# A change to a kernel

A Trainium2 kernel in raw Bass for eight cores. Each change is traced through the code before it is run; then its result is given, and at the end why.

## The inputs

From the reference program:

~~~python
kernel_name = 'mk_seq_preln_d1_jaxref_2048_1f938b'
def setup_inputs(seed: int = 0):
    np.random.seed(seed)
    _w = jnp.asarray
    def _L0_attn_setup():
        import jax, jax.numpy as jnp
        import numpy as np
        B, S, HIDDEN, H = (4, 4096, 2048, 16)
        HD = HIDDEN // H
        def apply_rope(x, inv_freq):
            seq_len = x.shape[1]
            t = jnp.arange(seq_len, dtype=jnp.float32)[:, None]
            angle = t * inv_freq[None, :]
            sin = jnp.sin(angle)[None, :, None, :]
            cos = jnp.cos(angle)[None, :, None, :]
            x1, x2 = (x[..., ::2], x[..., 1::2])
            return jnp.concatenate([x1 * cos - x2 * sin, x1 * sin + x2 * cos], axis=-1)
        key = jax.random.key(seed)
        ks = jax.random.split(key, 5)
        x = jax.random.normal(ks[0], (B, S, HIDDEN), dtype=jnp.float32)
        scale = 1.0 / np.sqrt(HIDDEN)
        wq = jax.random.normal(ks[1], (HIDDEN, HIDDEN), dtype=jnp.float32) * scale
        wk = jax.random.normal(ks[2], (HIDDEN, HIDDEN), dtype=jnp.float32) * scale
        wv = jax.random.normal(ks[3], (HIDDEN, HIDDEN), dtype=jnp.float32) * scale
        wo = jax.random.normal(ks[4], (HIDDEN, HIDDEN), dtype=jnp.float32) * scale
        inv_freq = (1.0 / 10000.0 ** (np.arange(0, HD, 2, dtype=np.float32) / HD)).astype(np.float32)
        inv_freq = jnp.asarray(inv_freq)
        return {'x': x, 'wq': wq, 'wk': wk, 'wv': wv, 'wo': wo, 'inv_freq': inv_freq}
    _L0_attn_in = _L0_attn_setup()
    def _L0_ffn_setup():
        import jax, jax.numpy as jnp
        import numpy as np
        ZERO_POINT = 128.0
        def _dequant(wq, scale):
            return (wq.astype(jnp.float32) - ZERO_POINT) * scale[:, None]
        key = jax.random.key(seed)
        ks = jax.random.split(key, 7)
        H, I = (2048, 8192)
        B, S = (2, 2048)
        hidden_state = jax.random.normal(ks[0], (B, S, H), dtype=jnp.float32)
        gate_w = jax.random.randint(ks[1], (I, H), 0, 256, dtype=jnp.int32)
        up_w = jax.random.randint(ks[2], (I, H), 0, 256, dtype=jnp.int32)
        down_w = jax.random.randint(ks[3], (H, I), 0, 256, dtype=jnp.int32)
        gate_scale = jax.random.uniform(ks[4], (I,), dtype=jnp.float32) * 0.02
        up_scale = jax.random.uniform(ks[5], (I,), dtype=jnp.float32) * 0.02
        down_scale = jax.random.uniform(ks[6], (H,), dtype=jnp.float32) * 0.02
        return {'hidden_state': hidden_state, 'gate_w': gate_w, 'gate_scale': gate_scale, 'up_w': up_w, 'up_scale': up_scale, 'down_w': down_w, 'down_scale': down_scale}
    _L0_ffn_in = _L0_ffn_setup()
    _d = {
        "L0_attn_x": _L0_attn_in["x"],
        "L0_attn_wq": _L0_attn_in["wq"],
        "L0_attn_wk": _L0_attn_in["wk"],
        "L0_attn_wv": _L0_attn_in["wv"],
        "L0_attn_wo": _L0_attn_in["wo"],
        "L0_attn_inv_freq": _L0_attn_in["inv_freq"],
        "L0_ffn_gate_w": _L0_ffn_in["gate_w"],
        "L0_ffn_gate_scale": _L0_ffn_in["gate_scale"],
        "L0_ffn_up_w": _L0_ffn_in["up_w"],
        "L0_ffn_up_scale": _L0_ffn_in["up_scale"],
        "L0_ffn_down_w": _L0_ffn_in["down_w"],
        "L0_ffn_down_scale": _L0_ffn_in["down_scale"],
    }
    _x0 = _d["L0_attn_x"]
    _d["L0_attn_x"] = jax.random.normal(jax.random.fold_in(jax.random.key(seed), 1), (1, 16384, 2048), dtype=_x0.dtype)
    del _x0
    return _d
~~~

## The kernel

This version passes the check below. Parts that the changes do not touch are left out, as marked.

~~~python
import contextlib
import numpy as np
import concourse.bass as bass
import concourse.mybir as mybir
import concourse.bass_utils as _bass_utils
from concourse.bass_utils import run_bass_kernel_spmd
_orig_run_command = _bass_utils.run_command
def _run_command_ldw(cmd, *args, **kwargs):
    cmd = ["--enable-ldw-opt=true" if c == "--enable-ldw-opt=false" else c
           for c in cmd]
    return _orig_run_command(cmd, *args, **kwargs)
_bass_utils.run_command = _run_command_ldw
F32 = mybir.dt.float32
BF16 = mybir.dt.bfloat16
U8 = mybir.dt.uint8
AF = mybir.ActivationFunctionType
ALU = mybir.AluOpType
AXX = mybir.AxisListType.X
S_OWN = 2048
D = 2048
H = 16
HD = 128
FI = 8192
NT = S_OWN // 128
NQ = S_OWN // 32
NIT = FI // 128
NPAIR = NIT // 2
NU = 2 * NPAIR + 2
INV_SQRT_HD = float(1.0 / np.sqrt(np.float32(HD)))
LN_EPS = 1e-5
MASK_NEG = -1e30
P0 = 16512
R0 = P0 + 3072
R1 = R0 + 65536
R2 = R1 + 65536
R3 = R2 + 32768
R4 = R3 + 12288
R5 = R4 + 24576
def proj_group(n):
    if n < 24:
        return n % 2, n // 2, 0
    if n < 32:
        return (n - 24) // 4, 12 + (n - 24) % 4, 0
    if n < 64:
        return 2 + (n - 32) // 16, (n - 32) % 16, 0
    m = n - 64
    return 4 + m // 16, (m % 16) // 4, m % 4
def quad_end(w):
    return (28, 32, 48, 64)[w] if w < 4 else 64 + 16 * (w - 3)
def x_tile(x_own, t):
    return x_own[t * 128:(t + 1) * 128, :].rearrange("(r k) f -> k r f", r=16)
def step_groups(t):
    if t == 0:
        return ()
    if t <= 12:
        return (2 * t - 2, 2 * t - 1)
    return (24 + t - 13,)
CHUNKS = (1, 2, 3, 4, 5, 6, 7, 0)
def unit(v):
    if v < 2:
        return 0, v, (0,)
    if v < NU - 2:
        return v // 2, v % 2, (0, 1)
    return 0, v % 2, (1,)
def sum_slot_free(sn):
    return (sn - 8) // 5, (0, 2, 4, 5, 6)[(sn - 8) % 5]
def down_by_dve(j):
    f, q, jj = j // 56, j % 56 // 8, j % 8
    before = (0, 1, 1, 2, 2, 3, 4)[q] * 8
    return 40 * f + before + (jj + 1 if q not in (1, 3) else 0)
def down_by_act(j):
    f, q, jj = j // 56, j % 56 // 8, j % 8
    before = (0, 0, 1, 1, 2, 2, 2)[q] * 8
    return 16 * f + before + (jj + 1 if q in (1, 3) else 0)
def stage_count(u):
    return sum(64 if v < 16 else 16 for v in range(u % 3, u + 1, 3))
def build():
    nc = bass.Bass("TRN2", target_bir_lowering=False)
    inp = lambda name, shape, dt: nc.dram_tensor(name, shape, dt, kind="ExternalInput").ap()
    x_own = inp("x_own", [S_OWN, D], F32)
    wv_t = inp("wv_t", [4, 128, 8192], F32)
    wk_t = inp("wk_t", [4, 128, 8192], F32)
    wq_t = inp("wq_t", [4, 128, 8192], F32)
    woT = inp("woT", [D, D], F32)
    gu_t = inp("gu_t", [NIT, 128, 4096], U8)
    wd_t = inp("wd_t", [32, 128, 4096], U8)
    gscale = inp("gscale", [128, NIT], F32)
    uscale = inp("uscale", [128, NIT], F32)
    dscale = inp("dscale", [128, D], F32)
    invf = inp("invf", [128, 64], F32)
    ident_bf = inp("ident_bf", [128, 128], BF16)
    mask_bf = inp("mask_bf", [128, 512], BF16)
    out_rows = nc.dram_tensor("out_rows", [S_OWN, D], F32, kind="ExternalOutput").ap()
    q_sc = nc.dram_tensor("q_sc", [NT, 128, 2048], BF16)
    k_sc = nc.dram_tensor("k_sc", [NT, 128, 2048], BF16)
    vg_sc = nc.dram_tensor("vg_sc", [NT, 128, 2048], BF16)
    y1_sc = nc.dram_tensor("y1_sc", [S_OWN, D], F32)
    a_sc = [nc.dram_tensor(f"a_sc{i}", [7, 8, 128, 2048], BF16) for i in range(2)]
    with contextlib.ExitStack() as ctx:
        sem = lambda name: ctx.enter_context(nc.semaphore(name))
        sem_n = lambda name, n: [sem(f"{name}{i}") for i in range(n)]
        at = lambda name, shape, dt, off: nc.alloc_sbuf_tensor_at(name, shape, dt, offset=off)
        s_ident = sem("s_ident")
        s_mask = sem("s_mask")
        s_const = sem("s_const")
        s_x = sem_n("s_x", 2)
        s_w = sem_n("s_w", 2)
        s_wo = sem("s_wo")
        s_stg = sem_n("s_stg", 3)
        s_at = sem_n("s_at", 2)
        s_av = sem_n("s_av", 2)
        s_xr = sem_n("s_xr", 2)
        s_y1s = sem_n("s_y1s", 2)
        s_gu = sem_n("s_gu", 2)
        s_hst = sem_n("s_hst", 2)
        s_uq = sem_n("s_uq", 16)
        s_ar = sem_n("s_ar", 4)
        s_dsc = sem("s_dsc")
        s_y1b = sem_n("s_y1b", 4)
        s_os = sem_n("s_os", 4)
        s_eps = sem("s_eps")
        s_bn = sem("s_bn")
        s_ag = sem("s_ag")
        s_ln = sem("s_ln")
        s_nm = sem("s_nm")
        s_app = sem("s_app")
        s_tp = sem("s_tp")
        s_tea = sem("s_tea")
        s_ted = sem("s_ted")
        s_pmm = sem("s_pmm")
        s_pev = sem("s_pev")
        s_qk = sem("s_qk")
        s_max = sem("s_max")
        s_exp = sem("s_exp")
        s_rden = sem("s_rden")
        s_norm = sem("s_norm")
        s_ptr = sem("s_ptr")
        s_pte = sem("s_pte")
        s_pv = sem("s_pv")
        s_oev = sem("s_oev")
        s_ymm = sem("s_ymm")
        s_yadd = sem("s_yadd")
        s_xv = sem("s_xv")
        s_xp = sem("s_xp")
        s_wv = sem("s_wv")
        s_wa = sem("s_wa")
        s_p = sem_n("s_p", 2)
        s_cp = sem_n("s_cp", 2)
        s_c21 = sem_n("s_c21", 2)
        s_y = sem_n("s_y", 2)
        s_c12 = sem_n("s_c12", 2)
        s_z = sem_n("s_z", 2)
        s_c22a = sem_n("s_c22a", 2)
        s_c11a = sem_n("s_c11a", 2)
        s_c22 = sem_n("s_c22", 2)
        s_c11 = sem_n("s_c11", 2)
        s_sg = sem_n("s_sg", 2)
        s_h = sem_n("s_h", 2)
        s_hc = sem_n("s_hc", 2)
        s_bv = sem("s_bv")
        s_ba = sem("s_ba")
        s_dj = sem("s_dj")
        s_dm = sem("s_dm")
        s_eva = sem("s_eva")
        s_evv = sem("s_evv")
        s_dd = sem("s_dd")
        s_om = sem("s_om")
        s_oa = sem("s_oa")
        s_o11 = sem("s_o11")
        s_os11 = sem("s_os11")
        ident = at("ident", [128, 128], BF16, P0)
        mask = at("mask", [128, 512], BF16, P0 + 256)
        gsc = at("gsc", [128, NIT], F32, P0 + 1280)
        usc = at("usc", [128, NIT], F32, P0 + 1536)
        invf_s = at("invf_s", [128, 64], F32, P0 + 1792)
        eps = at("eps", [128, 1], F32, P0 + 2048)
        bn6 = [at(f"bn6_{i}", [128, 24], F32, P0 + 2112 + 96 * i) for i in range(2)]
        mv = [at(f"mv{i}", [128, 2], F32, P0 + 2304 + 32 * i) for i in range(2)]
        lnv = [at(f"lnv{i}", [128, 1], F32, P0 + 2368 + 32 * i) for i in range(2)]
        rstd = [at(f"rstd{i}", [128, 1], F32, P0 + 2432 + 32 * i) for i in range(2)]
        negmr = [at(f"negmr{i}", [128, 1], F32, P0 + 2496 + 32 * i) for i in range(2)]
        nmx = [at(f"nmx{i}", [128, 4], F32, P0 + 2560 + 32 * i) for i in range(2)]
        den = [at(f"den{i}", [128, 4], F32, P0 + 2624 + 32 * i) for i in range(2)]
        rden = [at(f"rden{i}", [128, 4], F32, P0 + 2688 + 32 * i) for i in range(2)]
        wo = at("wo", [128, 16 * D], BF16, R0)
        xnT = at("xnT", [128, 16 * S_OWN], BF16, R1)
        pw = [at(f"pw{i}", [128, 8192], BF16, R2 + 16384 * i) for i in range(2)]
        stg = [at(f"stg{i}", [128, 2048], BF16, R3 + 4096 * i) for i in range(3)]
        xrow = [at(f"xrow{i}", [128, D], F32, R4 + 8192 * i) for i in range(2)]
        xn = [at(f"xn{i}", [128, D], BF16, R4 + 16384 + 4096 * i) for i in range(2)]
        qt = [at(f"qt{i}", [128, 2048], BF16, R4 + 12288 * i) for i in range(2)]
        kt = [at(f"kt{i}", [128, 2048], BF16, R4 + 12288 * i + 4096) for i in range(2)]
        vt = [at(f"vt{i}", [128, 2048], BF16, R4 + 12288 * i + 8192) for i in range(2)]
        aT = [at(f"aT{i}", [128, 2048], BF16, R2 + 4096 * i) for i in range(2)]
        pf = [at(f"pf{i}", [128, 512], F32, R2 + 8192 + 2048 * i) for i in range(2)]
        pb = [at(f"pb{i}", [128, 512], BF16, R2 + 12288 + 1024 * i) for i in range(2)]
        pT = [at(f"pT{i}", [128, 512], BF16, R2 + 14336 + 1024 * i) for i in range(2)]
        xr = [at(f"xr{i}", [128, D], F32, R2 + 16384 + 8192 * i) for i in range(2)]
        xn2 = [at(f"xn2_{i}", [128, D], BF16, R3 + 4096 * i) for i in range(2)]
        x2q = [[[at(f"x2q{b}{i}{k}", [128, 4096], BF16, R1 + 8192 * (4 * b + 2 * i + k))
                 for k in range(2)] for i in range(2)] for b in range(2)]
        x2s1 = [at(f"x2s1_{b}", [128, 4096], BF16, (R5, R0)[b]) for b in range(2)]
        x2s2 = [at(f"x2s2_{b}", [128, 4096], BF16, (R4, R0 + 8192)[b]) for b in range(2)]
        x2s5 = [at(f"x2s5_{b}", [128, 4096], BF16, (R4 + 12288, R0 + 16384)[b])
                for b in range(2)]
        gu8 = [at(f"gu8_{i}", [128, 4096], U8, (R3 + 8192, R2)[i]) for i in range(2)]
        wq_at = ((R4 + 10240, R4 + 20480, R4 + 8192, R4 + 22528),
                 (R2 + 4096, R2 + 6144, R2 + 8192, R2 + 10240))
        wq = [[at(f"wq{i}{k}", [128, 1024], BF16, wq_at[i][k]) for k in range(4)]
              for i in range(2)]
        ws_at = (R2 + 12288, R2 + 16384, R0 + 57344, R0 + 61440)
        ws = [at(f"ws{i}", [128, 1024], BF16, ws_at[i // 2] + 2048 * (i % 2)) for i in range(8)]
        m4, c21g, m3, y = ([at(f"{name}_{b}", [128, 512], F32,
                               R0 + 24576 + 4096 * i + 2048 * b) for b in range(2)]
                           for i, name in enumerate(("m4", "c21g", "m3", "yg")))
        sg = [[at(f"sg{b}{i}", [128, 512], F32, R0 + 40960 + 2048 * (4 * b + i))
               for i in range(4)] for b in range(2)]
        hx = [at(f"hx{b}", [128, 7 * 512], BF16, (R2 + 20480, R3)[b]) for b in range(2)]
        h12 = [at(f"h12_{b}", [128, 512], BF16, R2 + 27648 + 2048 * b) for b in range(2)]
        h21 = [at(f"h21_{b}", [128, 512], BF16, R2 + 28672 + 2048 * b) for b in range(2)]
        uq_at = (R1 + 16384, R0, R1, R0 + 16384)
        uq = [at(f"uq{i}", [128, 16384], U8, uq_at[i]) for i in range(4)]
        har_at = (R4 + 12288, R1 + 57344, R1 + 32768, R1 + 49152)
        har = [at(f"har{i}", [128, 4096], BF16, har_at[i]) for i in range(4)]
        wdb_at = (R4, R4 + 4096, R5, R5 + 4096)
        wdb = [at(f"wdb{i}", [128, 2048], BF16, wdb_at[i]) for i in range(4)]
        fe = at("fe", [128, 8 * 512], F32, R0 + 32768)
        c21 = at("c21", [128, 8 * 512], F32, R0 + 49152)
        c12 = at("c12", [128, 8 * 512], F32, R2)
        ot = [at(f"ot{i}", [128, 512], F32, R2 + 16384 + 2048 * i) for i in range(4)]
        y1b = [at(f"y1b{i}", [128, 512], F32, R2 + 24576 + 2048 * i) for i in range(4)]
        dsc = at("dsc", [128, D], F32, R3)
        ps = ctx.enter_context(nc.psum_tensor("ps", [128, 8 * 512], F32))
# ... lines 234 to 236 left out
        def bc_ap(t, offset, dims):
            return bass.AP(tensor=t, offset=offset,
                           ap=[[t.ap().ap[0][0], 128]] + [list(d) for d in dims])
        def wait_units_stored(e, u):
            for v in (u - 2, u - 1, u):
                e.wait_ge(s_stg[v % 3], stage_count(v))
        def x2_place(t, k):
            return x2q[t // 8][t % 8 // 4][k].ap().rearrange(
                "p (c s) -> p c s", c=8)[:, :, t % 4 * 128:(t % 4 + 1) * 128]
        def out_quarter(o):
            i = o % 32
            return (21, i) if i < 8 else (12, i - 8) if i < 16 else ((22, 11)[i % 2], (i - 16) // 2)
        def out_place(o):
            quarter, tt = out_quarter(o)
            tile = (tt // 4) * 8 + (4 if quarter > 20 else 0) + tt % 4
            col = (quarter % 2 == 0) * 1024 + o // 32 * 512
            return slice(tile * 128, (tile + 1) * 128), slice(col, col + 512)
        def out_chunk(o):
            quarter, tt = out_quarter(o)
            return o // 32 * 56 + {21: 16, 12: 32, 22: 48, 11: 48}[quarter] + tt
        def out_tile(o):
            quarter, tt = out_quarter(o)
            return o // 32 * 24 + {21: 0, 12: 8, 22: 16}[quarter] + tt
        block = ctx.enter_context(nc.Block())
        @block.sync
        def _(e):
            e.dma_start(out=xrow[0][:], in_=x_tile(x_own, 0)).then_inc(s_x[0], 16)
            e.dma_start(out=ident[:], in_=ident_bf).then_inc(s_ident, 16)
            e.dma_start(out=xrow[1][:], in_=x_tile(x_own, 1)).then_inc(s_x[1], 16)
            e.dma_start(out=mask[:], in_=mask_bf).then_inc(s_mask, 16)
            e.dma_start(out=gsc[:], in_=gscale).then_inc(s_const, 16)
            e.dma_start(out=usc[:], in_=uscale).then_inc(s_const, 16)
            e.dma_start(out=invf_s[:], in_=invf).then_inc(s_const, 16)
            def store_v(n):
                w, t, _ = proj_group(n)
                u = n // 4
                e.wait_ge(s_pev, n + 1)
                e.dma_start(
                    out=vg_sc.ap()[t][w * 32:(w + 1) * 32, :].rearrange(
                        "(h k) (r d) -> (k r) h d", h=4, r=16),
                    in_=stg[u % 3][:, (n % 4) * 512:(n % 4 + 1) * 512].rearrange(
                        "p (h d) -> p h d", h=4)).then_inc(s_stg[u % 3], 16)
            for t in range(NT):
                if t + 2 < NT:
                    e.wait_ge(s_app, t + 1)
                    e.dma_start(out=xrow[t % 2][:],
                                in_=x_tile(x_own, t + 2)).then_inc(s_x[t % 2], 16)
                if t >= 1:
                    for n in step_groups(t - 1):
                        store_v(n)
            for n in range(step_groups(NT - 1)[0], 64):
                store_v(n)
            def load_qk(i):
                if i >= 2:
                    e.wait_ge(s_qk, 4 * (i - 1))
                if i % 4 == 0:
                    wait_units_stored(e, 44 + i // 4)
                e.dma_start(out=qt[i % 2][:], in_=q_sc.ap()[i]).then_inc(s_at[i % 2], 16)
                e.dma_start(out=kt[i % 2][:], in_=k_sc.ap()[i]).then_inc(s_at[i % 2], 16)
            def load_v(i):
                if i >= 2:
                    e.wait_ge(s_pv, 4 * (i - 1))
                e.dma_start(out=vt[i % 2][:], in_=vg_sc.ap()[i]).then_inc(s_av[i % 2], 16)
            for u in range(16, 48):
                w, tb, _ = proj_group(4 * u)
                dst, fq = (k_sc, w - 4) if w < 8 else (q_sc, w - 8)
                e.wait_ge(s_pev, 4 * u + 4)
                e.dma_start(
                    out=dst.ap()[tb * 4:tb * 4 + 4, :, fq * 512:(fq + 1) * 512].rearrange(
                        "i d f -> d i f"),
                    in_=stg[u % 3].ap().rearrange("d (i f) -> d i f", i=4)).then_inc(
                    s_stg[u % 3], 16)
                if u == 44:
                    e.wait_ge(s_tp, NT)
                    for i in range(2):
                        load_qk(i)
                        load_v(i)
            e.wait_ge(s_pmm, 192)
            e.dma_start(out=xr[0][:], in_=x_own[0:128, :]).then_inc(s_xr[0], 16)
            e.dma_start(out=xr[1][:], in_=x_own[128:256, :]).then_inc(s_xr[1], 16)
            wait_units_stored(e, 47)
            e.dma_start(out=gu8[0][:], in_=gu_t[0]).then_inc(s_gu[0], 16)
            for i in range(2, NT):
                load_qk(i)
                load_v(i)
                if i >= 3:
                    t = i - 1
                    e.wait_ge(s_app, NT + t - 1)
                    e.wait_ge(s_y1s[t % 2], 16 * (t // 2))
                    e.dma_start(out=xr[t % 2][:],
                                in_=x_own[t * 128:(t + 1) * 128, :]).then_inc(s_xr[t % 2], 16)
            e.wait_ge(s_app, 2 * NT - 2)
            e.wait_ge(s_y1s[1], 16 * 7)
            e.dma_start(out=xr[1][:], in_=x_own[(NT - 1) * 128:NT * 128, :]).then_inc(s_xr[1], 16)
            def load_gu(v):
                pair, mat, _ = unit(v)
                if v >= 2:
                    e.wait_ge(s_wa, 4 * (v - 1))
                e.dma_start(out=gu8[v % 2][:], in_=gu_t[2 * pair + mat]).then_inc(
                    s_gu[v % 2], 16)
            def store_h(b, pair, ku):
                e.wait_ge(s_hc[b], 5 * (ku + 1))
                e.dma_start(
                    out=a_sc[b].ap()[:, pair // 4, :,
                                     pair % 4 * 512:(pair % 4 + 1) * 512].rearrange(
                        "m p s -> p m s"),
                    in_=hx[b].ap().rearrange("p (m s) -> p m s", m=7)).then_inc(s_hst[b], 16)
            def load_bytes(quarter, hh, f):
                e.dma_start(out=uq[quarter][:, hh * 4096:(hh + 1) * 4096],
                            in_=wd_t[(f * 4 + quarter) * 4 + hh]).then_inc(
                    s_uq[quarter * 4 + hh], 16)
            def load_h(j):
                m, c = j % 56 // 8, CHUNKS[j % 8]
                for b in range(2):
                    e.dma_start(out=har[j % 4][:, b * 2048:(b + 1) * 2048],
                                in_=a_sc[b].ap()[m, c]).then_inc(s_ar[j % 4], 16)
            def store_11(f, tt):
                rows, cols = out_place(32 * f + 17 + 2 * tt)
                e.wait_ge(s_o11, 8 * f + tt + 1)
                e.dma_start(out=out_rows[rows, cols],
                            in_=c12[:, tt * 512:(tt + 1) * 512]).then_inc(s_os11, 16)
            def wait_chunk_done(j):
                if j % 8 == 7:
                    e.wait_ge(s_dm, (j // 8 + 1) * 8)
                else:
                    e.wait_ge(s_dj, j // 8 * 7 + j % 8 + 1)
# ... lines 363 to 395 left out
                    load_bytes(1, j, 0)
                    load_bytes(3, j, 0)
                if j == 4:
                    e.wait_ge(s_y1s[0], 16 * 8)
                    e.wait_ge(s_y1s[1], 16 * 8)
                    e.dma_start(out=dsc[:], in_=dscale).then_inc(s_dsc, 16)
                if 40 <= j < 56 and j % 2 == 1:
                    hh = j % 8 // 2
                    e.wait_ge(s_bv, down_by_dve(j))
                    for quarter in ((0, 1) if j < 48 else (2, 3)):
                        load_bytes(quarter, hh, 1)
                for o in range(64):
                    if out_chunk(o) == j + 2:
                        if o >= 4:
                            e.wait_ge(s_oa, o - 3)
                        rows, cols = out_place(o)
                        e.dma_start(out=y1b[o % 4][:], in_=y1_sc.ap()[rows, cols]).then_inc(
                            s_y1b[o % 4], 16)
                    if out_chunk(o) == j - 1 and out_quarter(o)[0] != 11:
                        rows, cols = out_place(o)
                        e.wait_ge(s_oa, o + 1)
                        e.dma_start(out=out_rows[rows, cols],
                                    in_=ot[out_tile(o) % 4][:]).then_inc(
                            s_os[out_tile(o) % 4], 16)
                if 57 <= j < 65:
                    store_11(0, j - 57)
            rows, cols = out_place(62)
            e.wait_ge(s_oa, 63)
            e.dma_start(out=out_rows[rows, cols], in_=ot[47 % 4][:]).then_inc(s_os[47 % 4], 16)
            for tt in range(8):
                store_11(1, tt)
            for i in range(4):
                e.wait_ge(s_os[i], 16 * 12)
            e.wait_ge(s_os11, 16 * 16)
        @block.gpsimd
        def _(e):
            for w in range(12):
                src = (wv_t, wk_t, wq_t)[w // 4][w % 4]
                if w >= 2:
                    e.wait_ge(s_pmm, quad_end(w - 2))
                for i in range(4):
                    e.dma_start(out=pw[w % 2][:, i * 2048:(i + 1) * 2048],
                                in_=src[:, i * 2048:(i + 1) * 2048]).then_inc(s_w[w % 2], 16)
                if 2 <= w < 10:
                    for c in (2 * w - 4, 2 * w - 3):
                        e.dma_start(out=wo[:, c * D:(c + 1) * D],
                                    in_=woT[c * 128:(c + 1) * 128, :]).then_inc(s_wo, 16)
            e.wait_ge(s_tea, NT + 8)
            e.wait_ge(s_ted, NT + 8)
            piece = [slice(i * 512, (i + 1) * 512) for i in range(8)]
            for i in piece:
                e.tensor_tensor(x2s1[0][:, i], x2q[0][0][0][:, i], x2q[0][1][1][:, i],
                                ALU.add).then_inc(s_xp, 1)
            e.wait_ge(s_ymm, NQ)
            e.wait_ge(s_tea, NT + 12)
            e.wait_ge(s_ted, NT + 12)
            for i in piece:
                e.tensor_tensor(x2s5[1][:, i], x2q[1][0][0][:, i], x2q[1][0][1][:, i],
                                ALU.add).then_inc(s_xp, 1)
            e.wait_ge(s_tea, 2 * NT)
            e.wait_ge(s_ted, 2 * NT)
            for i in piece:
                e.tensor_tensor(x2s1[1][:, i], x2q[1][0][0][:, i], x2q[1][1][1][:, i],
                                ALU.add).then_inc(s_xp, 1)
            for f in range(2):
                for tt in range(8):
                    sl = slice(tt * 512, (tt + 1) * 512)
                    e.wait_ge(s_eva, 16 * f + 8 + tt + 1)
                    e.wait_ge(s_evv, 40 * f + tt + 1)
                    e.tensor_tensor(fe[:, sl], fe[:, sl], c12[:, sl], ALU.add).then_inc(s_dd, 1)
                for part in range(2):
                    c = (c21, c12)[part]
                    for tt in range(8):
                        sl = slice(tt * 512, (tt + 1) * 512)
                        e.wait_ge(s_evv, 40 * f + 16 + tt + 1)
                        e.wait_ge(s_om, 32 * f + 8 * part + tt + 1)
                        e.tensor_tensor(c[:, sl], fe[:, sl], c[:, sl],
                                        ALU.subtract).then_inc(s_dd, 1)
                for tt in range(8):
                    sl = slice(tt * 512, (tt + 1) * 512)
                    e.wait_ge(s_evv, 40 * f + 32 + tt + 1)
                    e.wait_ge(s_oa, 32 * f + 17 + 2 * tt + 1)
                    e.tensor_tensor(c12[:, sl], c12[:, sl], fe[:, sl], ALU.add).then_inc(s_o11, 1)
        @block.vector
        def _(e):
            e.memset(eps[:], LN_EPS).then_inc(s_eps, 1)
            def ln_stats(u):
                e.wait_ge(s_bn, u + 1)
                e.bn_aggr(mv[u % 2][:], bn6[u % 2][:]).then_inc(s_ag, 1)
            def ln_negmr(u):
                e.wait_ge(s_ln, 2 * u + 2)
                e.tensor_scalar(negmr[u % 2][:], mv[u % 2][:, 0:1], rstd[u % 2][:], -1.0,
                                ALU.mult, ALU.mult).then_inc(s_nm, 1)
            def ln_tile(t):
                e.wait_ge(s_x[t % 2], 16 * (t // 2 + 1))
                for i in range(4):
                    ins = e.bn_stats(bn6[t % 2][:, 6 * i:6 * i + 6],
                                     xrow[t % 2][:, 512 * i:512 * (i + 1)])
                ins.then_inc(s_bn, 1)
                ln_stats(t)
            ln_tile(0)
            ln_negmr(0)
            for t in range(NT):
                if t + 1 < NT:
                    ln_tile(t + 1)
                e.wait_ge(s_tp, t + 1)
                e.tensor_copy(
                    xnT.ap().rearrange("p (c s) -> p c s",
                                       c=16)[:, 0:8, t * 128:(t + 1) * 128],
                    bank_bf(2 * (t % 2)).rearrange("p (c s) -> p c s", c=8)).then_inc(
                    s_ted, 1)
                if t + 1 < NT:
                    ln_negmr(t + 1)
            def make_sum(sn):
                v, i = sn // 5, sn % 5
                left, right, op = ((2, 0, ALU.subtract), (1, 3, ALU.subtract), (0, 3, ALU.add),
                                   (0, 1, ALU.add), (2, 3, ALU.add))[i]
                e.wait_ge(s_wa, 4 * v + (2, 4, 4, 3, 4)[i])
                if sn >= 8:
                    before, p = sum_slot_free(sn)
                    for b in unit(before)[2]:
                        e.wait_ge(s_p[b], 7 * (before - 2 * b) + p + 1)
                e.tensor_tensor(ws[sn % 8][:], wq[v % 2][left][:], wq[v % 2][right][:],
                                op).then_inc(s_wv, 1)
            def make_down(j):
                f, q, jj = j // 56, j % 56 // 8, j % 8
                if q in (1, 3):
                    return
                i, k = ((2, 0), None, (1, 3), None, (0, 3), (0, 1), (2, 3))[q]
                e.wait_ge(s_uq[i * 4 + jj // 2], 16 * (f + 1))
                e.wait_ge(s_uq[k * 4 + jj // 2], 16 * (f + 1))
                if j >= 4:
                    if (j - 4) % 8 == 7:
                        e.wait_ge(s_dm, ((j - 4) // 8 + 1) * 8)
                    else:
                        e.wait_ge(s_dj, (j - 4) // 8 * 7 + (j - 4) % 8 + 1)
# ... lines 532 to 735 left out
            def output(o):
                f = o // 32
                quarter, tt = out_quarter(o)
                _, cols = out_place(o)
                sl = slice(tt * 512, (tt + 1) * 512)
                dst = c12[:, sl]
                if quarter != 11:
                    r = out_tile(o)
                    dst = ot[r % 4][:]
                    e.wait_ge(s_evv, 40 * f + {21: 0, 12: 8, 22: 24}[quarter] + tt + 1)
                    if r >= 4:
                        e.wait_ge(s_os[r % 4], 16 * (r // 4))
                    else:
                        e.wait_ge(s_hst[0], 16 * 32)
                        e.wait_ge(s_dsc, 16)
                else:
                    e.wait_ge(s_dd, 24 * f + 16 + tt + 1)
                src = (c21 if quarter > 20 else c12)[:, sl]
                e.tensor_tensor(dst, src, dsc[:, cols], ALU.mult).then_inc(s_om, 1)
                e.wait_ge(s_om, o + 1)
                e.wait_ge(s_y1b[o % 4], 16 * (o // 4 + 1))
                e.tensor_tensor(dst, dst, y1b[o % 4][:], ALU.add).then_inc(s_oa, 1)
            for j in range(112):
                f, q, jj = j // 56, j % 56 // 8, j % 8
                if q == 2:
                    output(f * 32 + jj)
                if q == 4:
                    output(f * 32 + 8 + jj)
                if q == 6:
                    output(f * 32 + 16 + 2 * jj)
                    output(f * 32 + 17 + 2 * jj)
                if j + 3 < 112:
                    make_down(j + 3)
                if jj == 7 and q in (1, 3, 4, 5, 6):
                    for tt in range(8):
                        eviction(f, q, tt)
        @block.tensor
        def _(e):
            def proj(n):
                w, t, j = proj_group(n)
                e.wait_ge(s_w[w % 2], 64 * (w // 2 + 1))
                if n >= 4:
                    e.wait_ge(s_pev, n - 3)
                for c in range(16):
                    if n < 64:
                        lhsT = xnT[:, c * S_OWN + t * 128:c * S_OWN + (t + 1) * 128]
                        rhs = pw[w % 2][:, c * 512:(c + 1) * 512]
                    else:
                        lhsT = pw[w % 2][:, j * 2048 + c * 128:j * 2048 + (c + 1) * 128]
                        rhs = xnT[:, c * S_OWN + t * 512:c * S_OWN + (t + 1) * 512]
                    ins = e.matmul(bank(4 + n % 4), lhsT, rhs, start=(c == 0),
                                   stop=(c == 15))
                ins.then_inc(s_pmm, 1)
            e.wait_ge(s_ident, 16)
            for t in range(NT):
                if t >= 2:
                    e.wait_ge(s_tea, t - 1)
                    e.wait_ge(s_ted, t - 1)
                e.wait_ge(s_app, t + 1)
                for c in range(16):
                    ins = e.transpose(
                        bank_bf(2 * (t % 2) + c // 8)[:, (c % 8) * 128:(c % 8 + 1) * 128],
                        xn[t % 2][:, c * 128:(c + 1) * 128], ident[:])
                ins.then_inc(s_tp, 1)
                for n in step_groups(t):
                    e.wait_ge(s_tea, t)
                    e.wait_ge(s_ted, t)
                    proj(n)
            e.wait_ge(s_tea, NT)
            e.wait_ge(s_ted, NT)
            for n in range(step_groups(NT - 1)[0] + 1, 192):
                proj(n)
            def second_ln_transposes(t, first_bank):
                if t >= 1:
                    e.wait_ge(s_tea, NT + t)
                    e.wait_ge(s_ted, NT + t)
                e.wait_ge(s_app, NT + t + 1)
                for c in range(16):
                    ins = e.transpose(
                        bank_bf(first_bank + c // 8)[:, (c % 8) * 128:(c % 8 + 1) * 128],
                        xn2[t % 2][:, c * 128:(c + 1) * 128], ident[:])
                ins.then_inc(s_tp, 1)
            e.wait_ge(s_mask, 16)
            e.wait_ge(s_pev, 192)
            e.wait_ge(s_wo, 16 * 16)
            for n in range(NQ + 7):
                if n < NQ:
                    i, a = n // 4, (n // 4) % 2
                    if n % 4 == 0:
                        e.wait_ge(s_at[a], 32 * (i // 2 + 1))
                    if n >= 2:
                        e.wait_ge(s_exp, n - 1)
                    e.matmul(bank(2 + n % 2), ident[:], mask[:], start=True, stop=False)
                    q3 = qt[a].ap().rearrange("p (c r) -> p r c", r=16)
                    k4 = kt[a].ap().rearrange("p (h r k) -> p r h k", h=H, r=16)
                    for j in range(4):
                        r = (n % 4) * 4 + j
                        ins = e.matmul(bank(2 + n % 2)[:, j * 128:(j + 1) * 128],
                                       q3[:, r, :], k4[:, r, :, :],
                                       start=False, stop=(j == 3))
                    ins.then_inc(s_qk, 1)
                q = n - 2
                if 0 <= q < NQ:
                    e.wait_ge(s_norm, q + 1)
                    if q >= 1:
                        e.wait_ge(s_pte, q)
                    for j in range(4):
                        ins = e.transpose(bank_bf(4)[:, j * 128:(j + 1) * 128],
                                          pb[q % 2][:, j * 128:(j + 1) * 128], ident[:])
# ... lines 845 to 941 left out
                        ins.then_inc(s_dj, 1)
        @block.scalar
        def _(e):
            def ln_rstd(u):
                e.wait_ge(s_ag, u + 1)
                e.activation(lnv[u % 2][:], mv[u % 2][:, 1:2], AF.Ln,
                             bias=eps[:]).then_inc(s_ln, 1)
                e.wait_ge(s_ln, 2 * u + 1)
                e.activation(rstd[u % 2][:], lnv[u % 2][:], AF.Exp,
                             scale=-0.5).then_inc(s_ln, 1)
            def ln_apply(u, x, dst):
                e.wait_ge(s_nm, u + 1)
                e.activation(dst, x, AF.Identity, scale=rstd[u % 2][:],
                             bias=negmr[u % 2][:]).then_inc(s_app, 1)
            def evict_proj(n):
                w, t, j = proj_group(n)
                u = n // 4
                if n % 4 == 0 and u >= 3:
                    e.wait_ge(s_stg[u % 3], stage_count(u - 3))
                e.wait_ge(s_pmm, n + 1)
                if n < 64:
                    out = stg[u % 3][:, (n % 4) * 512:(n % 4 + 1) * 512]
                    e.activation(out, bank(4 + n % 4), AF.Copy).then_inc(s_pev, 1)
                elif w < 8:
                    out = stg[u % 3].ap().rearrange("d (i j r k) -> d i j r k", i=4, j=4,
                                                    r=16)[:, :, j, :, :]
                    e.activation(out, bank(4 + n % 4).rearrange("d (i k r) -> d i r k", i=4,
                                                                r=16),
                                 AF.Copy).then_inc(s_pev, 1)
                else:
                    out = stg[u % 3].ap().rearrange("d (i j s) -> d i j s", i=4, j=4)[:, :, j, :]
                    e.activation(out, bank(4 + n % 4).rearrange("d (i s) -> d i s", i=4),
                                 AF.Copy, scale=INV_SQRT_HD).then_inc(s_pev, 1)
            e.wait_ge(s_eps, 1)
            for t in range(NT):
                ln_rstd(t)
                if t >= 2:
                    e.wait_ge(s_tp, t - 1)
                ln_apply(t, xrow[t % 2][:], xn[t % 2][:])
                if t >= 1:
                    for n in step_groups(t - 1):
                        evict_proj(n)
                e.wait_ge(s_tp, t + 1)
                e.activation(
                    xnT.ap().rearrange("p (c s) -> p c s",
                                       c=16)[:, 8:16, t * 128:(t + 1) * 128],
                    bank_bf(2 * (t % 2) + 1).rearrange("p (c s) -> p c s", c=8),
                    AF.Copy).then_inc(s_tea, 1)
            for n in range(step_groups(NT - 1)[0], 192):
                evict_proj(n)
            def second_ln(t):
                ln_rstd(NT + t)
                if t >= 2:
                    e.wait_ge(s_tp, NT + t - 1)
                ln_apply(NT + t, xr[t % 2][:], xn2[t % 2][:])
                e.dma_start(out=y1_sc.ap()[t * 128:(t + 1) * 128, :],
                            in_=xr[t % 2][:]).then_inc(s_y1s[t % 2], 16)
            def second_ln_evict(t):
                e.wait_ge(s_tp, NT + t + 1)
                e.activation(x2_place(t, 1), bank_bf(5 if t == NT - 1 else 1).rearrange(
                    "p (c s) -> p c s", c=8), AF.Copy).then_inc(s_tea, 1)
            def make_quarter(v, k):
                i = (2, 0, 1, 3)[k]
                e.wait_ge(s_gu[v % 2], 16 * (v // 2 + 1))
                if v >= 2:
                    e.wait_ge(s_wv, 5 * (v - 1))
                    for b in unit(v - 2)[2]:
                        e.wait_ge(s_p[b], 7 * (v - 2 - 2 * b) + 7)
                else:
                    e.wait_ge(s_pv, 60 if v == 0 and k < 2 else NQ)
                    if v == 1:
                        e.wait_ge(s_ymm, NQ)
                        e.wait_ge(s_norm, NQ)
                e.activation(wq[v % 2][i][:], gu8[v % 2][:, i * 1024:(i + 1) * 1024], AF.Copy,
                             bias=-128.0).then_inc(s_wa, 1)
            def make_down(j):
                f, q, jj = j // 56, j % 56 // 8, j % 8
                if q not in (1, 3):
                    return
                i = 0 if q == 1 else 3
                e.wait_ge(s_uq[i * 4 + jj // 2], 16 * (f + 1))
                if (j - 4) % 8 == 7:
                    e.wait_ge(s_dm, ((j - 4) // 8 + 1) * 8)
                else:
                    e.wait_ge(s_dj, (j - 4) // 8 * 7 + (j - 4) % 8 + 1)
                e.activation(wdb[j % 4][:], uq[i][:, jj * 2048:(jj + 1) * 2048], AF.Copy,
                             bias=-128.0).then_inc(s_ba, 1)
# ... lines 1029 to 1115 left out
def _lowbyte(a):
    return np.ascontiguousarray(
        a.view(np.uint8).reshape(a.shape[0], a.shape[1], 4)[:, :, 0])
def _stage_inputs(inputs):
# ... lines 1120 to 1125 left out
    gs, us, ds = (f32("L0_ffn_%s_scale" % c) for c in ("gate", "up", "down"))
    gw, uw, dw = (_lowbyte(i32("L0_ffn_%s_w" % c)) for c in ("gate", "up", "down"))
    def heads(w):
        return np.ascontiguousarray(
            w.reshape(4, 4, 128, 16, 128).transpose(0, 4, 1, 3, 2)).reshape(4, 128, 8192)
    def rows(w):
        return np.ascontiguousarray(
            w.reshape(4, 512, 16, 128).transpose(0, 3, 2, 1)).reshape(4, 128, 8192)
# ... lines 1134 to 1141 left out
    same = tok[:, None] == np.tile(tok, 4)[None, :]
# ... lines 1143 to 1154 left out
    for c in range(8):
        m = dict(common)
        m["x_own"] = np.ascontiguousarray(x[c * S_OWN:(c + 1) * S_OWN])
        per_core.append(m)
    return per_core
def kernel(**inputs):
    in_maps = _stage_inputs(inputs)
    nc = build()
    res = run_bass_kernel_spmd(nc, in_maps, core_ids=list(range(8)))
    out = np.concatenate([res.results[c]["out_rows"] for c in range(8)], axis=0)
    return out[None, :, :]
~~~

## The check

Each version is built for the chip and then run in the instruction-level simulator with its race detector on. The run must end, and the outputs must be finite and agree with the reference within bounds. A version can fail by a data race, a semaphore race, a deadlock, NaN or inf, wrong values, a read of memory that it has not written, or a refusal by the build. The simulator fills memory that was never written with NaN and refuses most reads of bytes that still belong to an earlier tile. The race detector takes semaphore waits and drains, with what follows from them, as order. Queue order serves between TensorE's matmuls and transposes, except in the row-tile case below; on another engine it does not order a compute instruction's write after an earlier compute instruction's read, whatever the distance. It also counts as data races, when nothing orders them, two engines on one PSUM bank and 32-partition quadrant, reads included; two matmuls from different row tiles of one tiling mode into one bank and quadrant; and two Pool instructions in which different Q7 cores both read or both write the same 16 partitions, the cores being counted from each operand's start partition. A wait on an engine's compute instruction covers its earlier compute instructions. Most reads of SBUF or PSUM bytes last written under another tensor's name are refused, padding included.

## Change 1, to the kernel above

~~~diff
--- before.py
+++ after.py
@@ -36,25 +36,27 @@
 R3 = R2 + 32768
 R4 = R3 + 12288
 R5 = R4 + 24576
+SECOND = 9
+RAMP = ([(0, t) for t in range(SECOND - 1)]
+        + [(w, t - (SECOND - 1) * w) for t in range(SECOND - 1, NT - 1) for w in range(2)]
+        + [(0, NT - 1)] + [(1, t) for t in range(NT - SECOND, NT)])
 def proj_group(n):
-    if n < 24:
-        return n % 2, n // 2, 0
     if n < 32:
-        return (n - 24) // 4, 12 + (n - 24) % 4, 0
+        return RAMP[n][0], RAMP[n][1], 0
     if n < 64:
         return 2 + (n - 32) // 16, (n - 32) % 16, 0
     m = n - 64
     return 4 + m // 16, (m % 16) // 4, m % 4
 def quad_end(w):
-    return (28, 32, 48, 64)[w] if w < 4 else 64 + 16 * (w - 3)
+    return (RAMP.index((0, NT - 1)) + 1, 32, 48, 64)[w] if w < 4 else 64 + 16 * (w - 3)
 def x_tile(x_own, t):
     return x_own[t * 128:(t + 1) * 128, :].rearrange("(r k) f -> k r f", r=16)
 def step_groups(t):
     if t == 0:
         return ()
-    if t <= 12:
-        return (2 * t - 2, 2 * t - 1)
-    return (24 + t - 13,)
+    if t < SECOND:
+        return (t - 1,)
+    return (SECOND - 1 + 2 * (t - SECOND), SECOND + 2 * (t - SECOND))
 CHUNKS = (1, 2, 3, 4, 5, 6, 7, 0)
 def unit(v):
     if v < 2:
@@ -103,8 +105,9 @@
         s_ident = sem("s_ident")
         s_mask = sem("s_mask")
         s_const = sem("s_const")
-        s_x = sem_n("s_x", 2)
+        s_x = sem_n("s_x", 8)
         s_w = sem_n("s_w", 2)
+        s_wh = sem("s_wh")
         s_wo = sem("s_wo")
         s_stg = sem_n("s_stg", 3)
         s_at = sem_n("s_at", 2)
@@ -186,7 +189,7 @@
         xnT = at("xnT", [128, 16 * S_OWN], BF16, R1)
         pw = [at(f"pw{i}", [128, 8192], BF16, R2 + 16384 * i) for i in range(2)]
         stg = [at(f"stg{i}", [128, 2048], BF16, R3 + 4096 * i) for i in range(3)]
-        xrow = [at(f"xrow{i}", [128, D], F32, R4 + 8192 * i) for i in range(2)]
+        xrow = [at(f"xrow{i}", [128, D], F32, R0 + 8192 * i) for i in range(8)]
         xn = [at(f"xn{i}", [128, D], BF16, R4 + 16384 + 4096 * i) for i in range(2)]
         qt = [at(f"qt{i}", [128, 2048], BF16, R4 + 12288 * i) for i in range(2)]
         kt = [at(f"kt{i}", [128, 2048], BF16, R4 + 12288 * i + 4096) for i in range(2)]
@@ -276,11 +279,14 @@
                         "(h k) (r d) -> (k r) h d", h=4, r=16),
                     in_=stg[u % 3][:, (n % 4) * 512:(n % 4 + 1) * 512].rearrange(
                         "p (h d) -> p h d", h=4)).then_inc(s_stg[u % 3], 16)
+            e.wait_ge(s_wh, 16)
+            for t in range(2, 8):
+                e.dma_start(out=xrow[t][:], in_=x_tile(x_own, t)).then_inc(s_x[t], 16)
             for t in range(NT):
-                if t + 2 < NT:
+                if t + 8 < NT:
                     e.wait_ge(s_app, t + 1)
-                    e.dma_start(out=xrow[t % 2][:],
-                                in_=x_tile(x_own, t + 2)).then_inc(s_x[t % 2], 16)
+                    e.dma_start(out=xrow[t % 8][:],
+                                in_=x_tile(x_own, t + 8)).then_inc(s_x[t % 8], 16)
                 if t >= 1:
                     for n in step_groups(t - 1):
                         store_v(n)
@@ -431,11 +437,16 @@
         def _(e):
             for w in range(12):
                 src = (wv_t, wk_t, wq_t)[w // 4][w % 4]
+                if w == 1:
+                    e.wait_ge(s_x[5], 16)
                 if w >= 2:
                     e.wait_ge(s_pmm, quad_end(w - 2))
                 for i in range(4):
                     e.dma_start(out=pw[w % 2][:, i * 2048:(i + 1) * 2048],
-                                in_=src[:, i * 2048:(i + 1) * 2048]).then_inc(s_w[w % 2], 16)
+                                in_=src[:, i * 2048:(i + 1) * 2048]).then_inc(
+                        s_wh if (w, i) == (0, 1) else s_w[w % 2], 16)
+                if w == 2:
+                    e.wait_ge(s_app, NT)
                 if 2 <= w < 10:
                     for c in (2 * w - 4, 2 * w - 3):
                         e.dma_start(out=wo[:, c * D:(c + 1) * D],
@@ -487,10 +498,10 @@
                 e.tensor_scalar(negmr[u % 2][:], mv[u % 2][:, 0:1], rstd[u % 2][:], -1.0,
                                 ALU.mult, ALU.mult).then_inc(s_nm, 1)
             def ln_tile(t):
-                e.wait_ge(s_x[t % 2], 16 * (t // 2 + 1))
+                e.wait_ge(s_x[t % 8], 16 * (t // 8 + 1))
                 for i in range(4):
                     ins = e.bn_stats(bn6[t % 2][:, 6 * i:6 * i + 6],
-                                     xrow[t % 2][:, 512 * i:512 * (i + 1)])
+                                     xrow[t % 8][:, 512 * i:512 * (i + 1)])
                 ins.then_inc(s_bn, 1)
                 ln_stats(t)
             ln_tile(0)
@@ -773,7 +784,9 @@
         def _(e):
             def proj(n):
                 w, t, j = proj_group(n)
-                e.wait_ge(s_w[w % 2], 64 * (w // 2 + 1))
+                if w == 0:
+                    e.wait_ge(s_wh, 16)
+                e.wait_ge(s_w[w % 2], 64 * (w // 2 + 1) - (0 if w % 2 else 16))
                 if n >= 4:
                     e.wait_ge(s_pev, n - 3)
                 for c in range(16):
@@ -803,7 +816,7 @@
                     proj(n)
             e.wait_ge(s_tea, NT)
             e.wait_ge(s_ted, NT)
-            for n in range(step_groups(NT - 1)[0] + 1, 192):
+            for n in range(step_groups(NT - 1)[-1] + 1, 192):
                 proj(n)
             def second_ln_transposes(t, first_bank):
                 if t >= 1:
@@ -977,7 +990,7 @@
                 ln_rstd(t)
                 if t >= 2:
                     e.wait_ge(s_tp, t - 1)
-                ln_apply(t, xrow[t % 2][:], xn[t % 2][:])
+                ln_apply(t, xrow[t % 8][:], xn[t % 2][:])
                 if t >= 1:
                     for n in step_groups(t - 1):
                         evict_proj(n)
~~~

### Trace

1. Hunks in order.
 - `RAMP`, `proj_group`, `quad_end`, `step_groups`: order of projection groups 0..31, and the group lists that TensorE, ScalarE and sync walk.
 - Semaphores: `s_x` grows from 2 to 8; `s_wh` is new.
 - `xrow`: two slots at R4 become eight at `R0 + 8192 * i`, inside `wo`'s bytes.
 - Sync: waits `s_wh`, loads x tiles 2..7, then loads tile t+8 in the loop.
 - Pool: waits `s_x[5]` at w=1; piece (0,1) signals `s_wh`; waits `s_app` NT at w=2 before `wo`.
 - Vector: `s_x[t % 8]`, `xrow[t % 8]`.
 - Tensor: split weight wait; the loop start after the ramp uses `[-1]`.
 - Scalar: `ln_apply` reads `xrow[t % 8]`.

2. `RAMP` by hand. (0,0)..(0,7) are n=0..7. t=8..14 gives (0,8),(1,0),(0,9),(1,1)...(0,14),(1,6), which are n=8..21. (0,15) is n=22. `range(NT - SECOND, NT)` is 7..15, so (1,7)..(1,15) are n=23..31. That is 8+14+1+9 = 32 entries, and each (w,t) for w=0,1 occurs once. Every `vg_sc` block of w=0 and w=1 is therefore stored exactly once.

3. `step_groups`: t=1..8 gives n=t-1; t=9 gives (8,9); t=12 gives (14,15); t=15 gives (20,21). TensorE then continues from `step_groups(NT - 1)[-1] + 1` = 22, with no gap. ScalarE evicts `step_groups(t - 1)` in trips 1..15, reaching n=19, then starts at `[0]` = 20. Sync stores the same lists and also resumes at 20. All three engines walk 0..191 once in order, so `s_pmm` and `s_pev` counts keep meaning n+1.

4. Is each projection's input tile present in `xnT`? At step 1, n=0 needs tile 0 and waits `s_tea` and `s_ted` >= 1. At step 9, n=8 needs tile 8 and n=9 tile 0; the wait is 9. At step 15, n=20 needs tile 14 and n=21 tile 6; the wait is 15. n=22 needs tile 15 after `e.wait_ge(s_tea, NT)` and its `s_ted` partner. All are covered.

5. PSUM: transposes use banks 0..3 and projections `bank(4 + n % 4)`. n=9 reuses bank 5, last used by n=5; `s_pev` >= 6 proves n=5 evicted. Transpose banks keep their `t - 1` waits. No new pair of engines meets in a bank.

6. Weight counts. For w=0, pieces 0, 2 and 3 give `s_w[0]` 48, and piece 1 gives `s_wh` 16. Tensor waits 16 on `s_wh` and 64-16 = 48, so all four pieces have landed. For w=2 the threshold is 112 = 48+64; for w=4, 176 = 48+128. For odd w, 64 and 128 are unchanged. Can w=2's pieces fill the wait of 48? They are issued after `s_pmm` >= `quad_end(0)` = 22+1 = 23, and n=22 is the last w=0 group, so that wait has already passed. For w=3, the limit 32 covers n=31, the last w=1 group. The same two limits prevent overwriting `pw[0]` or `pw[1]` under a matmul.

7. Addresses: eight times 8192 is 65536, so `xrow` fills R0..R1 exactly and stops at `xnT`. `wo` holds 16*2048*2 = 65536 bytes, the same range. Is `wo` written while `xrow` is live? Pool runs `e.wait_ge(s_app, NT)` before the first `wo` piece. `s_app` 16 is the sixteenth `ln_apply`, which covers ScalarE's earlier reads. It follows `s_nm`, `s_ln`, `s_ag` and `s_bn` back to the last `bn_stats`, covering VectorE's reads, and back through `s_x` to the loads. Both reads and writes are ordered before `wo`. `wo` is read only after `s_wo` 256, so its bytes carry `wo`'s name by then.

8. Reuse of an x slot. At sync trip t=0, `s_app` >= 1 precedes tile 8 into `xrow[0]`; at t=5, `s_app` >= 6 precedes tile 13 into `xrow[5]`; at t=7, `s_app` >= 8 precedes tile 15 into `xrow[7]`. The slot's earlier reads are finished by the chain of step 7. Vector waits 16 for tiles 0..7 and 32 for tiles 8..15, with one load outstanding per semaphore. The Trainium skill's DMA page warns that two DMAs in flight sharing one semaphore can pass a wait early; here each second load follows completion of the first.

9. Pool's `e.wait_ge(s_x[5], 16)` is a new waiter. Could tile 13 satisfy it instead of tile 5? Tile 13 is issued after `s_app` 6, hence after VectorE saw `s_x[5]` reach 16 for tile 5. Tile 5 alone takes the value from 0 to 16, and later increments cannot undo a >= wait. The suspicion of a semaphore race fails on that chain.

10. Cycles between queues. Sync blocks on `s_wh`; Pool issues w=0 with no prior wait, so it arrives. Pool then blocks on `s_x[5]`, whose load sync issues right after. TensorE needs w=0 from step 1 and w=1 first at n=9, step 9. Tiles 0..7 do not depend on w=1, so no loop closes there. Tile 15 is issued at sync trip 7, after stores through step 5, n=4, which ScalarE evicts in its trip 6; tile 15 is needed in trip 15. Pool's `s_app` NT wait follows `s_pmm` 23, which already needs all sixteen transposes.

11. Staging: n=12 (u=3, evicted in ScalarE trip 12) waits for the stores of n=0..3, issued at sync trips 2..5. n=16 waits for n=4..7, issued by trip 9; n=20 waits for n=8..11, issued by trip 11. Each of these units still posts four stores of 16, so its term in `stage_count` stays 64. TensorE's `n - 3` at n=21 needs groups 0..17 evicted, done in ScalarE trip 14. No hang.

12. Old bytes at R4: `qt[0]`, `kt[0]`, `vt[0]` and `qt[1]` now have no `xrow` beneath them. `kt[1]` and `vt[1]` still lie over `xn`, guarded by `e.wait_ge(s_tp, NT)` at u=44. The printed declarations total 115 semaphores before and 122 after, below the 256 on the core, of which some are reserved. The moved operands remain SBUF fp32 for ScalarE and VectorE.

13. `eviction` and parts of other engine bodies are left out, but the printed x path is complete from load through last read. No fault was found. The riskiest new access is the `wo` load over the eight `xrow` slots; `e.wait_ge(s_app, NT)` closes it. The forecast is that the version passes, the residual risk being the detector's view of the extra waiter on `s_x[5]`.

Verdict before the run: it passes the check (chance of passing: 88 in 100).

### Result

The version passed the check. It also gave the right result on a Trainium2 chip.

## Why change 1 passed

A near version failed with a semaphore race:

~~~text
SemaphoreRace: SP (I-188) waits for semaphore $111 s_w0 >= 40, which can be met by Pool (I-1442) (incremented it to 16), Pool (I-1443) (incremented it to 32), Pool (I-1444) (incremented it to 48) and also by Pool (I-1443) (incremented it to 32), Pool (I-1444) (incremented it to 48), Pool (I-1445) (incremented it to 64): on hardware the wait may pass after either.
~~~

From that version to this one:

~~~diff
--- before.py
+++ after.py
@@ -108,4 +108,5 @@
         s_x = sem_n("s_x", 8)
         s_w = sem_n("s_w", 2)
+        s_wh = sem("s_wh")
         s_wo = sem("s_wo")
         s_stg = sem_n("s_stg", 3)
@@ -279,5 +280,5 @@
                     in_=stg[u % 3][:, (n % 4) * 512:(n % 4 + 1) * 512].rearrange(
                         "p (h d) -> p h d", h=4)).then_inc(s_stg[u % 3], 16)
-            e.wait_ge(s_w[0], 40)
+            e.wait_ge(s_wh, 16)
             for t in range(2, 8):
                 e.dma_start(out=xrow[t][:], in_=x_tile(x_own, t)).then_inc(s_x[t], 16)
@@ -443,5 +444,6 @@
                 for i in range(4):
                     e.dma_start(out=pw[w % 2][:, i * 2048:(i + 1) * 2048],
-                                in_=src[:, i * 2048:(i + 1) * 2048]).then_inc(s_w[w % 2], 16)
+                                in_=src[:, i * 2048:(i + 1) * 2048]).then_inc(
+                        s_wh if (w, i) == (0, 1) else s_w[w % 2], 16)
                 if w == 2:
                     e.wait_ge(s_app, NT)
@@ -783,5 +785,7 @@
             def proj(n):
                 w, t, j = proj_group(n)
-                e.wait_ge(s_w[w % 2], 64 * (w // 2 + 1))
+                if w == 0:
+                    e.wait_ge(s_wh, 16)
+                e.wait_ge(s_w[w % 2], 64 * (w // 2 + 1) - (0 if w % 2 else 16))
                 if n >= 4:
                     e.wait_ge(s_pev, n - 3)
~~~

The near version broke in the pacing of sync's early loads of x tiles 2..7 against Pool's first weight quad. In the near version, sync ran `e.wait_ge(s_w[0], 40)` while all four pieces of w=0 added 16 each to `s_w[0]`, and nothing orders their completion. Three of the four reach 48, so different threes can meet 40. The message lists two such sets, I-1442 to I-1444 and I-1443 to I-1445. The rule comes from the message: different increments must not be able to meet one wait. The DMA page agrees that only the full count shows landed data.

Here piece (0,1) alone adds to `s_wh`, and `e.wait_ge(s_wh, 16)` needs its whole count. Because `s_w[0]` loses those 16, `proj` waits for `s_wh` when w is 0 and for 64-16 = 48 on `s_w[0]`; later even quads wait for 112, 176 and so on. Pieces of w=2 cannot help fill the 48, since they follow `quad_end(0)` = 23.

The other risk, `wo` written over the eight `xrow` slots, is closed by `e.wait_ge(s_app, NT)`. It covers every `ln_apply` and, through `s_nm`, `s_ln`, `s_ag` and `s_bn`, every `bn_stats` read and load.

The trace in hindsight. The forecast was right. Step 6 decided it: 48 plus the 16 on `s_wh` is every piece of w=0, and w=2 starts only after group n=22. Steps 7 to 9 close the `xrow` reuse. Recounted: 32 `RAMP` entries, 65536 bytes, 115 and 122 semaphores, and trips 12, 14 and 11 in the staging step all hold. The trace did not ask why `s_wh` exists, which the near version's run shows. The result settles the doubt about Pool's wait on `s_x[5]`, in the simulator. The chip run gave the right result for this version; no chip run of the near version is shown. Step 13 rests partly on left-out engine bodies, and says so.

To carry over. When a wait is meant to pass part way through several DMAs that share a semaphore, give the DMA it stands for its own semaphore, wait for that DMA's full 16 there and also before its data is used, and lower every later threshold on the old semaphore by what was moved.
